# A change to a kernel

A Trainium2 kernel in raw Bass. Each change is traced through the code before it is run; then its result is given, and at the end why.

## The inputs

From the reference program:

~~~python
kernel_name = 'mk_rec_standalone_d1_rec_r8_1de338'
_drawn_inputs = setup_inputs
def setup_inputs(seed: int=0):
    np.random.seed(seed)
    _w = jnp.asarray
    def _rec_inputs():
        import jax
        import jax.numpy as jnp
        _rk = jax.random.key(seed)
        r_hist_items = -0.000161372 + 0.999968 * jax.random.normal(jax.random.fold_in(_rk, 1), (2048, 200, 128), jnp.float32)
        r_hist_mask = jax.random.bernoulli(jax.random.fold_in(_rk, 2), 0.5013, (2048, 200))
        r_hist_age_hours = jax.random.uniform(jax.random.fold_in(_rk, 3), (2048, 200), jnp.float32, 0.0, 168)
        r_hist_popularity = jax.random.uniform(jax.random.fold_in(_rk, 4), (2048, 200), jnp.float32, 0.0, 0.999999)
        return (r_hist_items, r_hist_mask, r_hist_age_hours, r_hist_popularity)
    r_hist_items, r_hist_mask, r_hist_age_hours, r_hist_popularity = _rec_inputs()
    def _L0_rec_setup():
        import jax, jax.numpy as jnp
        import numpy as np
        B, T, D = (512, 200, 128)
        K_SHORT = 5
        key = jax.random.key(seed)
        ks = jax.random.split(key, 8)
        hist_items = jax.random.normal(ks[0], (B, T, D), dtype=jnp.float32)
        hist_mask = jax.random.randint(ks[1], (B, T), 0, 2).astype(bool)
        hist_mask = hist_mask.at[:, 0].set(True)
        hist_age_hours = jax.random.uniform(ks[2], (B, T), dtype=jnp.float32) * 168.0
        hist_popularity = jax.random.uniform(ks[3], (B, T), dtype=jnp.float32)
        s = 1.0 / float(np.sqrt(D))
        Wq = jax.random.normal(ks[4], (D, D), dtype=jnp.float32) * s
        Wk = jax.random.normal(ks[5], (D, D), dtype=jnp.float32) * s
        Wv = jax.random.normal(ks[6], (D, D), dtype=jnp.float32) * s
        gate_w = jax.random.normal(ks[7], (1, 2), dtype=jnp.float32) * 0.5
        gate_b = jnp.zeros((1,), dtype=jnp.float32)
        ln_gamma = jnp.ones((D,), dtype=jnp.float32)
        ln_beta = jnp.zeros((D,), dtype=jnp.float32)
        decay_alpha = jnp.asarray(0.05, dtype=jnp.float32)
        return {'hist_items': hist_items, 'hist_mask': hist_mask, 'hist_age_hours': hist_age_hours, 'hist_popularity': hist_popularity, 'Wq': Wq, 'Wk': Wk, 'Wv': Wv, 'gate_w': gate_w, 'gate_b': gate_b, 'ln_gamma': ln_gamma, 'ln_beta': ln_beta, 'decay_alpha': decay_alpha}
    _L0_rec_all = _L0_rec_setup()
    _L0_rec_in = {k: v for k, v in _L0_rec_all.items() if k in ('Wq', 'Wk', 'Wv', 'gate_w', 'gate_b', 'ln_gamma', 'ln_beta', 'decay_alpha')}
    del _L0_rec_all
    return {'r_hist_items': r_hist_items, 'r_hist_mask': r_hist_mask, 'r_hist_age_hours': r_hist_age_hours, 'r_hist_popularity': r_hist_popularity, 'L0_rec_Wq': _L0_rec_in['Wq'], 'L0_rec_Wk': _L0_rec_in['Wk'], 'L0_rec_Wv': _L0_rec_in['Wv'], 'L0_rec_gate_w': _L0_rec_in['gate_w'], 'L0_rec_gate_b': _L0_rec_in['gate_b'], 'L0_rec_ln_gamma': _L0_rec_in['ln_gamma'], 'L0_rec_ln_beta': _L0_rec_in['ln_beta'], 'L0_rec_decay_alpha': _L0_rec_in['decay_alpha']}
def setup_inputs(seed=0):
    import zlib
    import numpy as np
    out = dict(_drawn_inputs(seed))
    spreads = {'L0_rec_ln_gamma': (1.0, 0.2), 'L0_rec_ln_beta': (0.0, 0.1)}
    factors = {'r_hist_popularity': 64.0, 'L0_rec_gate_w': 8.0}
    for name, (base, spread) in spreads.items():
        noise = np.random.default_rng([zlib.crc32(name.encode()), seed]).standard_normal(out[name].shape)
        drawn = base * np.exp(spread * noise) if base else spread * noise
        out[name] = jnp.asarray(drawn.astype(out[name].dtype))
    for name, factor in factors.items():
        out[name] = (out[name] * factor).astype(out[name].dtype)
    return out
~~~

## The kernel

This version passes the check below. Parts that the changes do not touch are left out, as marked.

~~~python
from contextlib import ExitStack
import concourse.bass as bass
from concourse import mybir
F32 = mybir.dt.float32
BF16 = mybir.dt.bfloat16
I32 = mybir.dt.int32
U8 = mybir.dt.uint8
ALU = mybir.AluOpType
ACT = mybir.ActivationFunctionType
AX_X = mybir.AxisListType.X
P = 128
USERS_PER_CHUNK = 16
CHUNKS = 4
PAIR = 2
STRIP = P // CHUNKS
GROUP = USERS_PER_CHUNK * CHUNKS
BLOCKS = P // USERS_PER_CHUNK
WINDOW = 5
X_SLOTS = 3
UNROLL = 6
TILE_RING = UNROLL // 2
FIRST_LOOP, LOOPS = 5, 4
MASKED = -1.0e30
HALVES = 2
SV = 13
SV_HALF = (SV + 1) // 2
class Step:
    def __init__(self, const, it=None, stride=UNROLL):
        self.const, self.it, self.stride = const, it, stride
    def __add__(self, n):
        return Step(self.const + n, self.it, self.stride)
    def __sub__(self, n):
        return self + -n
    def per(self, n):
        return Step(self.const // n, self.it, self.stride // n)
    def times(self, factor, plus=0):
        if self.it is None:
            return factor * self.const + plus
        return self.it * (factor * self.stride) + (factor * self.const + plus)
    def due(self, factor, plus=0):
        return self.it is not None or factor * self.const + plus > 0
    def inside(self, first, end):
        return self.it is not None or first <= self.const < end
def run_steps(eng, step, first, last):
    for i in range(first, FIRST_LOOP):
        step(Step(i))
    with eng.Fori(0, LOOPS) as it:
        for u in range(UNROLL):
            step(Step(FIRST_LOOP + u, it))
    for i in range(FIRST_LOOP + UNROLL * LOOPS, last + 1):
        step(Step(i))
def build(nc, items, mask, age, popularity, Wq, Wk, Wv, gate_w, gate_b, ln_gamma, ln_beta, decay_alpha, out):
    USERS, T, D = items.shape
    J = T // BLOCKS
    HALF = [0, (J + 1) // 2, J]
    GROUPS = USERS // GROUP
    TILES = USERS // P
    SP_ = J - SV
    SCALE = 1.0 / float(D) ** 0.5
    assert D == P and GROUPS >= FIRST_LOOP + UNROLL * LOOPS
    items_g = items.rearrange("(g c b) (t j) d -> g (b t) c (j d)", c=CHUNKS, b=USERS_PER_CHUNK, t=BLOCKS)
    rows = items.rearrange("u t d -> (u t) d")
# ... lines 63 to 67 left out
    with ctx:
        def sb(name, shape, dt=F32):
            return ctx.enter_context(nc.sbuf_tensor(name, shape, dt))
        def ps(name):
            return ctx.enter_context(nc.psum_tensor(name, [P, 512], F32))
        def sem(name):
            return ctx.enter_context(nc.semaphore(name))
# ... lines 75 to 104 left out
        row_base = sb("row_base", [P, 1])
        win_w = sb("win_w", [P, WINDOW])
        gate_win = [sb(f"gate_win{s}", [P, WINDOW]) for s in range(TILE_RING)]
        gate_long = [sb(f"gate_long{s}", [P, 1]) for s in range(TILE_RING)]
        row_idx = [sb(f"row_idx{s}", [P, 1], I32) for s in range(TILE_RING)]
        window = sb("window", [P, WINDOW, D])
        user = sb("user", [P, D])
        stats = sb("stats", [P, 6])
# ... lines 113 to 120 left out
        tiny = sb("tiny", [P, 2])
        qk = sb("qk", [P, D])
        wv_t = sb("wv_t", [P, D])
        gamma = sb("gamma", [P, D])
        beta = sb("beta", [P, D])
        gw = sb("gw", [P, 2])
        gb = sb("gb", [P, 1])
        alpha = sb("alpha", [P, 8])
        wq_sb, wk_sb, wv_sb = [products[0][:, n, :] for n in range(3)]
        sums_ps = [ps("sums_ps0"), ps("sums_ps1")]
        query_ps = [ps("query_ps0"), ps("query_ps1")]
        attn_ps = ps("attn_ps")
        turn_ps = ps("turn_ps")
        max_ps = ps("max_ps")
        val_ps = ps("val_ps")
        dens_ps = attn_ps[:, 0:PAIR * (D + 1)].rearrange("p (h w) -> p h w", h=PAIR)[:, :, D]
        mean_t_ps = turn_ps[:, 0:PAIR * USERS_PER_CHUNK]
        max_t_ps = max_ps[0:CHUNKS, 0:P]
        max_p_ps = max_ps[:, P:P + CHUNKS]
        attended_t_ps = val_ps[:, 0:P]
        long_ps = max_ps[:, P + CHUNKS:P + CHUNKS + D]
        x_loaded = [[sem(f"x_loaded{s}_{n}") for n in range(2 * HALVES)] for s in range(X_SLOTS)]
        x_free = sem("x_free")
        users_loaded = sem("users_loaded")
        consts_loaded = sem("consts_loaded")
        consts_built = sem("consts_built")
        consts_cast = sem("consts_cast")
        weights_ps = sem("weights_ps")
        weights_ready = sem("weights_ready")
        psum_cleared = sem("psum_cleared")
        alpha_v = sem("alpha_v")
        alpha_a = sem("alpha_a")
        mask_w_ready = sem("mask_w_ready")
        sums_ready = sem("sums_ready")
        sums_copied = sem("sums_copied")
        mean_turned = sem("mean_turned")
        mean_copied = sem("mean_copied")
        query_ready = sem("query_ready")
        query_copied = sem("query_copied")
        products_ready = sem("products_ready")
        scored_a = sem("scored_a")
# ... lines 162 to 208 left out
        def spread_count(k):
            return k.per(TILE_RING).times(16 * CHUNKS, 16 * CHUNKS)
        @block.sync
        def _(sp):
            def load_users(k):
                if k.due(2):
                    sp.wait_ge(ctx_sums, k.times(2))
                sp.sem_inc(held_sync, 1)
                if k.due(1):
                    sp.wait_ge(age_exp_ready, k.times(1))
                sp.sem_inc(held_sync, 1)
                at = k.times(1)
                sp.dma_start(mask_n[:, :], mask_t[at]).then_inc(users_loaded, 16)
                sp.dma_start(age_n[:, :], age_t[at]).then_inc(users_loaded, 16)
                sp.dma_start(pop_n[:, :], pop_t[at]).then_inc(users_loaded, 16)
            def load_rows(g, h):
                if g.due(2, h + 1 - 2 * X_SLOTS):
                    sp.wait_ge(x_free, g.times(2, h + 1 - 2 * X_SLOTS))
                sp.sem_inc(held_sync, 1)
                for q in range(HALVES):
                    sp.dma_start(x[g.const % X_SLOTS][:, PAIR * h:PAIR * (h + 1), HALF[q]:HALF[q + 1], :]
                                 .rearrange("p c j d -> p c (j d)"),
                                 items_g[g.times(1)][:, PAIR * h:PAIR * (h + 1), HALF[q] * D:HALF[q + 1] * D])\
                      .then_inc(x_loaded[g.const % X_SLOTS][HALVES * h + q], 16)
            def spread_logs(k, h):
                if h == 0:
                    sp.wait_ge(logs_summed, k.times(1, 1))
                    sp.sem_inc(held_sync, 1)
                    sp.wait_ge(scale_ready, k.times(1, 1))
                    sp.sem_inc(held_sync, 1)
                for c in range(CHUNKS):
                    first = (h * CHUNKS + c) * USERS_PER_CHUNK
                    sp.dma_start(logs_p[(2 * k.const + h) % UNROLL][:, c, :],
                                 logs_n[first:first + USERS_PER_CHUNK, :, :])\
                      .then_inc(logs_spread[k.const % TILE_RING][h], 16)
            def step(i):
                if i.const % 2 == 0 and i.inside(-2, GROUPS - 2):
                    load_users((i + 2).per(2))
                if i.inside(0, GROUPS):
                    load_rows(i, 0)
                if i.const % 2 == 1 and i.inside(-1, GROUPS - 1):
                    spread_logs((i + 1).per(2), 1)
                if i.inside(0, GROUPS):
                    load_rows(i, 1)
                if i.const % 2 == 0 and i.inside(-2, GROUPS - 2):
                    spread_logs((i + 2).per(2), 0)
            run_steps(sp, step, -2, GROUPS - 1)
        @block.gpsimd
        def _(pool):
            nc.gpsimd.memset(ident[:, :], 0.0).then_inc(consts_built, 1)
            nc.gpsimd.memset(pick[:, :, :], 0.0).then_inc(consts_built, 1)
            nc.gpsimd.memset(own[:, :], 1.0).then_inc(consts_built, 1)
            nc.gpsimd.memset(ones8[:, :], 1.0).then_inc(consts_built, 1)
            nc.gpsimd.memset(tiny[:, 0:1], 1e-12).then_inc(consts_built, 1)
            nc.gpsimd.memset(tiny[:, 1:2], 1e-5).then_inc(consts_built, 1)
            nc.gpsimd.iota(times_i, [[1, T]], base=0, channel_multiplier=0).then_inc(consts_built, 1)
            nc.gpsimd.iota(base_i[:, :], [[0, 1]], base=0, channel_multiplier=T).then_inc(consts_built, 1)
            pool.wait_ge(consts_built, 8)
            nc.gpsimd.affine_select(out=ident[:, :], in_=ident[:, :], compare_op=ALU.not_equal, fill=1.0, base=0,
                                    pattern=[[-1, P]], channel_multiplier=1).then_inc(consts_built, 1)
            nc.gpsimd.affine_select(out=own[:, :], in_=own[:, :], compare_op=ALU.is_ge, fill=0.0, base=0,
                                    pattern=[[-BLOCKS, USERS_PER_CHUNK]], channel_multiplier=1).then_inc(consts_built, 1)
# ... lines 271 to 277 left out
            nc.gpsimd.affine_select(out=own[:, :], in_=own[:, :], compare_op=ALU.is_ge, fill=0.0, base=BLOCKS - 1,
                                    pattern=[[BLOCKS, USERS_PER_CHUNK]], channel_multiplier=-1)\
                .then_inc(consts_built, 1)
            pool.wait_ge(weights_ps, 2)
            def multiply(g, c):
                pool.wait_ge(query_copied, g.times(2, c // PAIR + 1))
                if g.due(CHUNKS, c + 1 - 2):
                    pool.wait_ge(scored_a, g.times(CHUNKS, c + 1 - 2))
                nc.gpsimd.tensor_tensor(products[c % 2][:, :, :], x[g.const % X_SLOTS][:, c, SV:J, :],
                                        query_sb[c // PAIR][:, c % PAIR:c % PAIR + 1, :].to_broadcast([P, SP_, D]), ALU.mult)\
                    .then_inc(products_ready, 1)
            def mask_decay(k):
# ... lines 290 to 300 left out
            def sum_logs(k):
                pool.wait_ge(log_ready, k.times(1, 1))
                pool.wait_ge(penalty_ready, k.times(1, 1))
                nc.gpsimd.tensor_tensor(logs_n[:, :, 0:J], decay[:, :].rearrange("p (t j) -> p t j", t=BLOCKS),
                                        logs_n[:, :, 0:J], ALU.add)\
                    .then_inc(logs_summed, 1)
            def fetch_windows(k, first, end):
                if first == 0:
                    pool.wait_ge(row_idx_ready, k.times(1, 1))
                    if k.due(WINDOW + 1):
                        pool.wait_ge(short_sums, k.times(WINDOW + 1))
                    pool.sem_inc(held_gpsimd, 1)
                for w in range(first, end):
                    nc.gpsimd.indirect_dma_start(
                        out=window[:, w, :], out_offset=None, in_=rows[:, :],
                        in_offset=bass.IndirectOffsetOnAxis(ap=row_idx[k.const % TILE_RING][:, 0:1], axis=0),
                        element_offset=w * D).then_inc(window_loaded, 16)
            def step(i):
                even, odd = i.const % 2 == 0, i.const % 2 == 1
                fetch, kf = even and i.inside(4, GROUPS + 4), (i - 4).per(2)
                if even and i.inside(-2, GROUPS - 2):
                    sum_logs((i + 2).per(2))
                if (i - 1).inside(0, GROUPS):
                    multiply(i - 1, 2)
                if fetch:
                    fetch_windows(kf, 0, 2)
                if (i - 1).inside(0, GROUPS):
                    multiply(i - 1, 3)
                if fetch:
                    fetch_windows(kf, 2, 4)
                if i.inside(0, GROUPS):
                    multiply(i, 0)
                if odd and i.inside(-3, GROUPS - 3):
                    mask_decay((i + 3).per(2))
                if fetch:
                    fetch_windows(kf, 4, WINDOW)
                if i.inside(0, GROUPS):
                    multiply(i, 1)
            run_steps(pool, step, -3, GROUPS + 2)
        @block.scalar
        def _(act):
            nc.scalar.preload_act_table_set("natural_log_exp_and_others")
            act.dma_start(wq_sb, Wq).then_inc(consts_loaded, 16)
            act.dma_start(wk_sb, Wk).then_inc(consts_loaded, 16)
            act.dma_start(wv_sb, Wv).then_inc(consts_loaded, 16)
            act.dma_start(alpha[:, 0:1], decay_alpha.to_broadcast([P, 1])).then_inc(consts_loaded, 16)
            act.dma_start(gw[:, :], gate_w.to_broadcast([P, 2])).then_inc(consts_loaded, 16)
            act.dma_start(gb[:, :], gate_b.to_broadcast([P, 1])).then_inc(consts_loaded, 16)
            act.dma_start(gamma[:, :], ln_gamma.to_broadcast([P, D])).then_inc(consts_loaded, 16)
            act.dma_start(beta[:, :], ln_beta.to_broadcast([P, D])).then_inc(consts_loaded, 16)
            act.wait_ge(alpha_v, 2)
            nc.scalar.activation(alpha[:, 3:4], alpha[:, 2:3], ACT.Exp, scale=-1.0).then_inc(alpha_a, 1)
            act.wait_ge(alpha_a, 1)
            nc.scalar.activation(alpha[:, 4:5], alpha[:, 3:4], ACT.Ln, bias=1.0).then_inc(alpha_a, 1)
            act.wait_ge(alpha_v, 5)
            act.wait_ge(consts_built, 8)
            def exp_age(k):
                act.wait_ge(users_loaded, k.times(48, 48))
                if k.due(1):
                    act.wait_ge(logs_summed, k.times(1))
                nc.scalar.activation(decay[:, :], age_n[:, :], ACT.Exp, scale=alpha[:, 7:8]).then_inc(age_exp_ready, 1)
            def log_decay(k):
                act.wait_ge(decay_ready, k.times(1, 1))
                nc.scalar.activation(decay[:, :], decay[:, :], ACT.Ln, bias=tiny[:, 0:1]).then_inc(log_ready, 1)
            def exp_gate(k):
                act.wait_ge(gate_chain, k.times(5, 5))
                nc.scalar.activation(ez, abs_z, ACT.Exp, scale=-1.0).then_inc(gate_exp, 1)
            def sum_products(g, c, first, end):
                if first == 0:
                    act.wait_ge(products_ready, g.times(CHUNKS, c + 1))
                for j in range(first, end):
                    ins = nc.scalar.activation(products[c % 2][:, j, :], products[c % 2][:, j, :], ACT.Copy,
                                               accum_out=raw[g.const % 2][:, c, SV + j:SV + j + 1])
                if end == SP_:
                    ins.then_inc(scored_a, 1)
            def exponentials(g):
                act.wait_ge(shifted, g.times(1, 1))
                if g.due(1):
                    act.wait_ge(exp_sums_ready, g.times(1))
                if g.due(1):
                    act.wait_ge(attn_w_ready, g.times(1))
                nc.scalar.activation(exps[:, :, :], logits[:, :, :], ACT.Exp).then_inc(exps_ready, 1)
            def copy_attended(g):
                act.wait_ge(inv_den_ready, g.times(1, 1))
                if g.due(1):
                    act.wait_ge(attended_turned, g.times(1))
                for h in range(2):
                    ins = nc.scalar.activation(attended[:, h, :], attn_ps[:, (D + 1) * h:(D + 1) * h + D], ACT.Copy,
                                               scale=inv_den[:, h:h + 1])
                ins.then_inc(attended_ready, 1)
            def copy_attended_t(k):
                act.wait_ge(attended_turned, k.times(2, 2))
                if k.due(1):
                    act.wait_ge(long_ready, k.times(1))
                nc.scalar.activation(attended_t[:, :], attended_t_ps, ACT.Copy).then_inc(attended_copied, 1)
            def copy_sums(g, h):
                act.wait_ge(sums_ready, g.times(2, h + 1))
                if g.due(2, h):
                    act.wait_ge(mean_turned, g.times(2, h))
                nc.scalar.activation(sums_sb[:, :], sums_ps[h][:, 0:D], ACT.Copy).then_inc(sums_copied, 1)
            def copy_mean(g, h):
                act.wait_ge(mean_turned, g.times(2, h + 1))
                if g.due(2, h):
                    act.wait_ge(query_ready, g.times(2, h))
                nc.scalar.activation(mean_t[:, :, :], mean_t_ps.rearrange("p (b t) -> p b t", t=1)
                                     .to_broadcast([P, PAIR * USERS_PER_CHUNK, BLOCKS]), ACT.Copy)\
                    .then_inc(mean_copied, 1)
            def copy_query(g, h):
                if g.due(CHUNKS, PAIR * (h + 1) - CHUNKS):
                    act.wait_ge(products_ready, g.times(CHUNKS, PAIR * (h + 1) - CHUNKS))
                act.wait_ge(query_ready, g.times(2, h + 1))
                nc.scalar.activation(query_sb[h][:, :, :].rearrange("p c d -> p (c d)"), query_ps[h][:, 0:PAIR * D],
                                     ACT.Copy).then_inc(query_copied, 1)
            def inverse_deviation(k):
                act.wait_ge(stats_ready, k.times(2, 2))
                nc.scalar.activation(ln_var, mean_var1, ACT.Ln, bias=tiny[:, 1:2]).then_inc(ln_var_ready, 1)
                act.wait_ge(ln_var_ready, k.times(1, 1))
                nc.scalar.activation(rstd, ln_var, ACT.Exp, scale=-0.5).then_inc(rstd_ready, 1)
            def store(k):
                act.wait_ge(result_ready, k.times(1, 1))
                act.dma_start(out_t[k.times(1)], result[:, :]).then_inc(stored, 16)
            def step(i):
                even, odd = i.const % 2 == 0, i.const % 2 == 1
                load, behind = i.inside(0, GROUPS), (i - 1).inside(0, GROUPS)
                gates, kg = odd and i.inside(-1, GROUPS - 1), (i + 1).per(2)
                prepare, kp = odd and i.inside(-3, GROUPS - 3), (i + 3).per(2)
                finish, kf = odd and i.inside(5, GROUPS + 5), (i - 5).per(2)
                if even and i.inside(6, GROUPS + 6):
                    store((i - 6).per(2))
                if load:
                    copy_sums(i, 0)
                if behind:
                    sum_products(i - 1, 2, 0, 6)
                if load:
                    copy_mean(i, 0)
                if behind:
                    sum_products(i - 1, 2, 6, SP_)
                if load:
                    copy_query(i, 0)
                if even and i.inside(4, GROUPS + 4):
                    copy_attended_t((i - 4).per(2))
                if behind:
                    sum_products(i - 1, 3, 0, SP_)
                if gates:
                    exp_gate(kg)
                if finish:
                    inverse_deviation(kf)
                if prepare:
                    exp_age(kp)
                if load:
                    copy_sums(i, 1)
                    sum_products(i, 0, 0, 6)
                    copy_mean(i, 1)
                    sum_products(i, 0, 6, SP_)
                if prepare:
                    log_decay(kp)
                if load:
                    sum_products(i, 1, 0, 2)
                if behind:
                    exponentials(i - 1)
                if load:
                    copy_query(i, 1)
                    sum_products(i, 1, 2, SP_)
                if (i - 2).inside(0, GROUPS):
                    copy_attended(i - 2)
            run_steps(act, step, -3, GROUPS + 4)
            act.wait_ge(stored, 16 * TILES)
        @block.tensor
        def _(pe):
            pe.wait_ge(consts_loaded, 16 * 8)
            pe.wait_ge(consts_built, 13)
            pe.matmul(max_ps[:, 0:D], wq_sb, wk_sb, start=True, stop=True).then_inc(weights_ps, 1)
            pe.transpose(val_ps[:, 0:D], wv_sb, ident[:, :]).then_inc(weights_ps, 1)
            pe.wait_ge(weights_ready, 2)
            pe.wait_ge(psum_cleared, 4)
            def masked_sums(g, h, q):
                if q == 0:
                    pe.wait_ge(mask_w_ready, g.times(1, 1))
                    if g.due(2, h - 1):
                        pe.wait_ge(sums_copied, g.times(2, h - 1))
                pe.wait_ge(x_loaded[g.const % X_SLOTS][HALVES * h + q], g.per(X_SLOTS).times(16, 16))
                first, end = HALF[q], HALF[q + 1]
                for j in range(first, end):
                    for c in range(PAIR):
                        at = STRIP * (2 * c + j % 2)
# ... lines 486 to 490 left out
            def turn_sums(g, h):
                pe.wait_ge(sums_copied, g.times(2, h + 1))
                pe.matmul(mean_t_ps, sums_sb[:, :], pick[:, :, :].rearrange("p c b -> p (c b)"),
                          start=True, stop=True).then_inc(mean_turned, 1)
            def queries(g, h):
                pe.wait_ge(mean_copied, g.times(2, h + 1))
                if g.due(2 * CHUNKS, 2 * (PAIR * (h + 1) - CHUNKS)):
                    pe.wait_ge(scored_v, g.times(2 * CHUNKS, 2 * (PAIR * (h + 1) - CHUNKS)))
                for c in range(PAIR):
                    users = mean_t[:, USERS_PER_CHUNK * c:USERS_PER_CHUNK * (c + 1), :]
                    mm = pe.matmul(query_ps[h][:, D * c:D * (c + 1)], users.rearrange("p b t -> p (b t)"),
                                   qk[:, :], start=True, stop=True)
                mm.then_inc(query_ready, 1)
            def turn_maxes(g):
                pe.wait_ge(maxes_ready, g.times(1, 1))
                pe.transpose(max_t_ps, maxes[:, :], ident[:, :]).then_inc(maxes_turned, 1)
            def spread_gmax(g):
                pe.wait_ge(gmax_ready, g.times(2, 2))
                pe.matmul(max_p_ps, gmax_wide[:, :, :].rearrange("c b t -> c (b t)"),
                          ident[0:CHUNKS, 0:CHUNKS], start=True, stop=True).then_inc(gmax_spread, 1)
            def attention_sums(g, h, first, end):
                if h == 0 and first == 0:
                    pe.wait_ge(attn_w_ready, g.times(1, 1))
                    if g.due(1):
# ... lines 515 to 533 left out
            def turn_attended(g):
                pe.wait_ge(attended_ready, g.times(1, 1))
                if g.per(2).due(1):
                    pe.wait_ge(attended_copied, g.per(2).times(1))
                for h in range(2):
                    at = GROUP * (g.const % 2) + PAIR * USERS_PER_CHUNK * h
# ... lines 540 to 542 left out
            def project_values(k):
                pe.wait_ge(attended_copied, k.times(1, 1))
                pe.wait_ge(shifted, k.times(2, 4 if (k + 1).inside(0, TILES) else 2))
                pe.matmul(long_ps, attended_t[:, :], wv_t[:, :], start=True, stop=True).then_inc(long_ready, 1)
            def step(i):
                load, attend, g = i.inside(0, GROUPS), (i - 2).inside(0, GROUPS), i - 2
                if i.const % 2 == 1 and i.inside(5, GROUPS + 5):
                    project_values((i - 5).per(2))
                if load:
                    masked_sums(i, 0, 0)
                    masked_sums(i, 0, 1)
                if attend:
                    attention_sums(g, 0, 0, 8)
                if load:
                    turn_sums(i, 0)
                if attend:
                    attention_sums(g, 0, 8, J)
                if load:
                    queries(i, 0)
                if (i - 3).inside(0, GROUPS):
                    turn_attended(i - 3)
                if load:
                    masked_sums(i, 1, 0)
                    masked_sums(i, 1, 1)
                if attend:
                    attention_sums(g, 1, 0, 8)
                if load:
                    turn_sums(i, 1)
                if attend:
                    attention_sums(g, 1, 8, 16)
                if (i - 1).inside(0, GROUPS):
                    turn_maxes(i - 1)
                if attend:
                    attention_sums(g, 1, 16, J)
                    softmax_denominators(g)
                if (i - 1).inside(0, GROUPS):
                    spread_gmax(i - 1)
                if load:
                    queries(i, 1)
            run_steps(pe, step, 0, GROUPS + 3)
        @block.vector
        def _(dve):
            for bank in (sums_ps[0], sums_ps[1], attn_ps):
                nc.vector.memset(bank[:, :], 0.0).then_inc(psum_cleared, 1)
            dve.wait_ge(psum_cleared, 3)
            nc.vector.memset(dens_ps, 1.0).then_inc(psum_cleared, 1)
            dve.wait_ge(consts_built, 8)
            nc.vector.tensor_copy(times[:, :], times_i).then_inc(consts_cast, 1)
            nc.vector.tensor_copy(row_base[:, :], base_i[:, :]).then_inc(consts_cast, 1)
            dve.wait_ge(consts_loaded, 16 * 8)
            nc.vector.tensor_scalar(alpha[:, 1:2], alpha[:, 0:1], -1.0, None, ALU.mult).then_inc(alpha_v, 1)
            dve.wait_ge(alpha_v, 1)
            nc.vector.tensor_tensor(alpha[:, 2:3], alpha[:, 0:1], alpha[:, 1:2], ALU.max).then_inc(alpha_v, 1)
            nc.vector.tensor_scalar(alpha[:, 5:6], alpha[:, 0:1], 0.0, None, ALU.max).then_inc(alpha_v, 1)
            dve.wait_ge(alpha_v, 3)
            dve.wait_ge(alpha_a, 2)
            nc.vector.tensor_tensor(alpha[:, 6:7], alpha[:, 5:6], alpha[:, 4:5], ALU.add).then_inc(alpha_v, 1)
            dve.wait_ge(alpha_v, 4)
            nc.vector.tensor_scalar(alpha[:, 7:8], alpha[:, 6:7], 1e-6, -1.0, ALU.add, ALU.mult).then_inc(alpha_v, 1)
            dve.wait_ge(weights_ps, 2)
            nc.vector.tensor_copy(qk[:, :], max_ps[:, 0:D]).then_inc(weights_ready, 1)
            nc.vector.tensor_copy(wv_t[:, :], val_ps[:, 0:D]).then_inc(weights_ready, 1)
            dve.wait_ge(consts_cast, 2)
            def build_mask_weights(g):
                k = g.per(2)
                dve.wait_ge(logs_spread[k.const % TILE_RING][g.const % 2], spread_count(k))
                if g.due(2, -2):
                    dve.wait_ge(sums_ready, g.times(2, -2))
                logs = logs_p[g.const % UNROLL]
                for c in range(CHUNKS):
                    w = nc.vector.scalar_tensor_tensor(
                        out=mask_w[g.const % 2][:, c, :, :],
                        in0=logs[:, c, 0:J].rearrange("p (j b) -> p j b", b=1).to_broadcast([P, J, USERS_PER_CHUNK]),
                        scalar=MASKED / 2,
                        in1=own[:, :].rearrange("p (j b) -> p j b", j=1).to_broadcast([P, J, USERS_PER_CHUNK]),
                        op0=ALU.is_gt, op1=ALU.mult)
                w.then_inc(mask_w_ready, 1)
            def score(g, c, first, end):
                h = c // PAIR
                if first == 0 and c % PAIR == 0:
                    dve.wait_ge(query_copied, g.times(2, h + 1))
                for j in range(first, end):
                    if j in (0, SV_HALF):
                        if g.due(2 * CHUNKS, 2 * c - 1 + (j > 0)):
                            dve.wait_ge(scored_v, g.times(2 * CHUNKS, 2 * c - 1 + (j > 0)))
                    ins = nc.vector.tensor_tensor_reduce(
                        unused_v[:, j, :], x[g.const % X_SLOTS][:, c, j, :], query_ps[h][:, D * (c % PAIR):D * (c % PAIR + 1)],
                        1.0, 0.0, ALU.mult, ALU.add, raw[g.const % 2][:, c, j:j + 1])
                    if j in (SV_HALF - 1, SV - 1):
                        ins.then_inc(scored_v, 1)
            def scale_logits(g):
# ... lines 634 to 638 left out
                nc.vector.tensor_tensor(logits[:, :, :], raw[g.const % 2][:, :, :],
                                        logs[:, :, J:J + 1].to_broadcast([P, CHUNKS, J]), ALU.mult)\
                    .then_inc(logits_scaled, 1)
            def add_logs(g):
                dve.wait_ge(logits_scaled, g.times(1, 1))
                nc.vector.tensor_tensor(logits[:, :, :], logits[:, :, :], logs_p[g.const % UNROLL][:, :, 0:J], ALU.add)\
                    .then_inc(logits_ready, 1)
            def partition_maxes(g):
                dve.wait_ge(logits_ready, g.times(1, 1))
                nc.vector.tensor_reduce(maxes[:, :], logits[:, :, :], AX_X, ALU.max).then_inc(maxes_ready, 1)
            def user_maxes(g):
                dve.wait_ge(maxes_turned, g.times(1, 1))
                nc.vector.tensor_reduce(gmax[:, :], max_t_ps.rearrange("c (b t) -> c b t", t=BLOCKS), AX_X, ALU.max)\
                    .then_inc(gmax_ready, 1)
            def widen_maxes(g):
                dve.wait_ge(gmax_ready, g.times(2, 1))
                nc.vector.tensor_copy(gmax_wide[:, :, :], gmax[:, :].rearrange("c (b t) -> c b t", t=1)
                                      .to_broadcast([CHUNKS, USERS_PER_CHUNK, BLOCKS])).then_inc(gmax_ready, 1)
            def shift(g):
                dve.wait_ge(gmax_spread, g.times(1, 1))
                nc.vector.tensor_tensor(logits[:, :, :], logits[:, :, :],
                                        max_p_ps.rearrange("p (c j) -> p c j", j=1).to_broadcast([P, CHUNKS, J]),
                                        ALU.subtract).then_inc(shifted, 1)
            def build_attention_weights(g):
                dve.wait_ge(exps_ready, g.times(1, 1))
                if g.due(2):
                    dve.wait_ge(x_free, g.times(2))
                nc.vector.tensor_tensor(
                    attn_w[:, :, :, :].rearrange("p c j b -> p (c j) b"),
                    exps[:, :, :].rearrange("p c (j b) -> p (c j) b", b=1).to_broadcast([P, CHUNKS * J, USERS_PER_CHUNK]),
                    own[:, :].rearrange("p (j b) -> p j b", j=1).to_broadcast([P, CHUNKS * J, USERS_PER_CHUNK]),
                    ALU.mult).then_inc(attn_w_ready, 1)
                if g.due(1):
                    dve.wait_ge(attn_sums_ready, g.times(1))
                nc.vector.tensor_reduce(exp_sums[:, :], exps[:, :, :], AX_X, ALU.add).then_inc(exp_sums_ready, 1)
            def invert_denominators(g):
                dve.wait_ge(attn_sums_ready, g.times(1, 1))
                if g.due(1):
                    dve.wait_ge(attended_ready, g.times(1))
                nc.vector.reciprocal(inv_den[:, :], dens_ps).then_inc(inv_den_ready, 1)
            def count_masks(k):
                dve.wait_ge(users_loaded, k.times(48, 48))
                if k.due(1):
                    dve.wait_ge(decay_ready, k.times(1))
                if k.due(1):
                    dve.wait_ge(penalty_ready, k.times(1))
                nc.vector.tensor_scalar(maskf[:, :], mask_n[:, :], 1.0, None, ALU.mult, ALU.add, accum_out=cnt)\
                    .then_inc(maskf_ready, 1)
            def start_scale(k):
                dve.wait_ge(maskf_ready, k.times(1, 1))
                nc.vector.tensor_scalar(cnt_eps, cnt, 1e-6, None, ALU.add).then_inc(scale_chain, 1)
            def invert_scale(k):
                dve.wait_ge(scale_chain, k.times(2, 1))
                nc.vector.reciprocal(inv_eps, cnt_eps).then_inc(scale_chain, 1)
            def place_scale(k):
                dve.wait_ge(scale_chain, k.times(2, 2))
                kk = k - 1
                if kk.inside(0, TILES):
                    dve.wait_ge(logs_spread[kk.const % TILE_RING][0], spread_count(kk))
                    dve.wait_ge(logs_spread[kk.const % TILE_RING][1], spread_count(kk))
                nc.vector.tensor_scalar(logs_n[:, :, J], ones8[:, :], inv_eps, SCALE, ALU.mult, ALU.mult)\
                    .then_inc(scale_ready, 1)
            def bound_counts(k):
                dve.wait_ge(maskf_ready, k.times(1, 1))
                nc.vector.tensor_scalar(cnt1, cnt, 1.0, None, ALU.max).then_inc(user_counts, 1)
                nc.vector.tensor_scalar(cnt_min, cnt, 1.0, None, ALU.min).then_inc(user_counts, 1)
            def invert_counts(k):
                dve.wait_ge(user_counts, k.times(2, 2))
                nc.vector.tensor_scalar(denom, cnt1, float(WINDOW), None, ALU.min).then_inc(user_derived, 1)
                nc.vector.reciprocal(inv_min, cnt_min).then_inc(user_derived, 1)
                nc.vector.tensor_scalar(below[:, :], times[:, :], cnt1, None, ALU.is_lt).then_inc(user_windows, 1)
            def place_windows(k):
                dve.wait_ge(user_derived, k.times(2, 2))
                nc.vector.tensor_tensor(start, cnt1, denom, ALU.subtract).then_inc(user_windows, 1)
                nc.vector.reciprocal(inv_denom, denom).then_inc(user_windows, 1)
            def window_weights(k):
                dve.wait_ge(user_windows, k.times(4, 3))
                if k.due(1):
                    dve.wait_ge(row_base_moved, k.times(1))
                if k.due(16 * WINDOW, 16 * WINDOW * (1 - TILE_RING)):
                    dve.wait_ge(window_loaded, k.times(16 * WINDOW, 16 * WINDOW * (1 - TILE_RING)))
                nc.vector.tensor_tensor(row_idx[k.const % TILE_RING][:, :], start, row_base[:, :], ALU.add)\
                    .then_inc(row_idx_ready, 1)
                nc.vector.tensor_scalar(win_w[:, :], times[:, 0:WINDOW], denom, inv_denom, ALU.is_lt, ALU.mult)\
                    .then_inc(user_windows, 1)
                nc.vector.scalar_tensor_tensor(out=below[:, :], in0=times[:, :], scalar=start, in1=below[:, :],
                                               op0=ALU.is_ge, op1=ALU.mult).then_inc(lastk_ready, 1)
            def window_sums(k):
                dve.wait_ge(row_idx_ready, k.times(1, 1))
                nc.vector.tensor_scalar(row_base[:, :], row_base[:, :], float(P * T), None, ALU.add)\
                    .then_inc(row_base_moved, 1)
                dve.wait_ge(lastk_ready, k.times(1, 1))
# ... lines 731 to 735 left out
            def gate_logit_pop(k):
                dve.wait_ge(ctx_sums, k.times(2, 2))
                nc.vector.tensor_scalar(z1, pop_sum, gw[:, 0:1], None, ALU.mult).then_inc(gate_chain, 1)
            def gate_logit_age(k):
                dve.wait_ge(gate_chain, k.times(5, 1))
                nc.vector.scalar_tensor_tensor(out=z2, in0=age_sum, scalar=gw[:, 1:2], in1=z1, op0=ALU.mult,
                                               op1=ALU.add).then_inc(gate_chain, 1)
            def gate_logit(k):
                dve.wait_ge(gate_chain, k.times(5, 2))
                nc.vector.tensor_scalar(z, z2, inv_denom, gb[:, 0:1], ALU.mult, ALU.add).then_inc(gate_chain, 1)
            def gate_magnitude(k):
                dve.wait_ge(gate_chain, k.times(5, 3))
                nc.vector.scalar_tensor_tensor(out=abs_z, in0=z, scalar=-1.0, in1=z, op0=ALU.mult, op1=ALU.max)\
                    .then_inc(gate_chain, 1)
                nc.vector.tensor_scalar(positive, z, 0.0, None, ALU.is_ge).then_inc(gate_chain, 1)
            def gate_denominator(k):
                dve.wait_ge(gate_exp, k.times(1, 1))
                nc.vector.tensor_scalar(e1, ez, 1.0, None, ALU.add).then_inc(gate_tail, 1)
            def gate_large(k):
                dve.wait_ge(gate_tail, k.times(6, 1))
                nc.vector.reciprocal(large, e1).then_inc(gate_tail, 1)
            def gate_small(k):
                dve.wait_ge(gate_tail, k.times(6, 2))
                nc.vector.tensor_tensor(small, ez, large, ALU.mult).then_inc(gate_tail, 1)
            def gate_gap(k):
                dve.wait_ge(gate_tail, k.times(6, 3))
                nc.vector.tensor_tensor(gap, large, small, ALU.subtract).then_inc(gate_tail, 1)
            def gate_value(k):
                dve.wait_ge(gate_tail, k.times(6, 4))
                nc.vector.scalar_tensor_tensor(out=gate, in0=gap, scalar=positive, in1=small, op0=ALU.mult,
                                               op1=ALU.add).then_inc(gate_tail, 1)
            def gate_rest(k):
                dve.wait_ge(gate_tail, k.times(6, 5))
                nc.vector.tensor_scalar(omg, gate, -1.0, 1.0, ALU.mult, ALU.add).then_inc(gate_tail, 1)
            def gate_weights(k):
                dve.wait_ge(user_windows, k.times(4, 4))
                nc.vector.tensor_scalar(gate_win[k.const % TILE_RING][:, :], win_w[:, :], gate, None, ALU.mult)\
                    .then_inc(gates_ready, 1)
                dve.wait_ge(gate_tail, k.times(6, 6))
                nc.vector.tensor_tensor(gate_long[k.const % TILE_RING][:, :], omg, inv_min, ALU.mult)\
                    .then_inc(gates_ready, 1)
            def short_term(k, w):
                if w == 0:
                    dve.wait_ge(window_loaded, k.times(16 * WINDOW, 16 * WINDOW))
                    dve.wait_ge(gates_ready, k.times(2, 2))
                    nc.vector.tensor_scalar(user[:, :], window[:, 0, :], gate_win[k.const % TILE_RING][:, 0:1], None,
                                            ALU.mult).then_inc(short_sums, 1)
                else:
                    dve.wait_ge(short_sums, k.times(WINDOW + 1, w))
                    nc.vector.scalar_tensor_tensor(out=user[:, :], in0=window[:, w, :],
                                                   scalar=gate_win[k.const % TILE_RING][:, w:w + 1], in1=user[:, :],
                                                   op0=ALU.mult, op1=ALU.add).then_inc(short_sums, 1)
            def add_long_term(k):
                dve.wait_ge(long_ready, k.times(1, 1))
                dve.wait_ge(short_sums, k.times(WINDOW + 1, WINDOW))
                nc.vector.scalar_tensor_tensor(out=user[:, :], in0=long_ps, scalar=gate_long[k.const % TILE_RING][:, 0:1],
                                               in1=user[:, :], op0=ALU.mult, op1=ALU.add).then_inc(short_sums, 1)
            def measure(k):
                dve.wait_ge(short_sums, k.times(WINDOW + 1, WINDOW + 1))
                nc.vector.bn_stats(stats[:, :], user[:, :]).then_inc(stats_ready, 1)
            def measure_all(k):
                dve.wait_ge(stats_ready, k.times(2, 1))
                dve.sem_inc(held_vector, 1)
                nc.vector.bn_aggr(mean_var, stats[:, :]).then_inc(stats_ready, 1)
            def normalise(k):
                dve.wait_ge(rstd_ready, k.times(1, 1))
                if k.due(16):
                    dve.wait_ge(stored, k.times(16))
                nc.vector.tensor_scalar(result[:, :], user[:, :], mean_var0, rstd, ALU.subtract, ALU.mult)\
                    .then_inc(normed_ready, 1)
            def scale_normed(k):
                dve.wait_ge(normed_ready, k.times(2, 1))
                nc.vector.tensor_tensor(result[:, :], result[:, :], gamma[:, :], ALU.mult).then_inc(normed_ready, 1)
            def add_beta(k):
                dve.wait_ge(normed_ready, k.times(2, 2))
                nc.vector.tensor_tensor(result[:, :], result[:, :], beta[:, :], ALU.add).then_inc(result_ready, 1)
            def step(i):
                g, d, odd = i - 1, i - 1, i.const % 2 == 1
                behind, ahead = g.inside(0, GROUPS), i.inside(0, GROUPS)
                logs, kl = not odd and i.inside(-2, GROUPS - 2), (i + 2).per(2)
                prepare, kp = odd and i.inside(-3, GROUPS - 3), (i + 3).per(2)
                gates, kg = odd and i.inside(-1, GROUPS - 1), (i + 1).per(2)
                finish, kf = odd and i.inside(5, GROUPS + 5), (i - 5).per(2)
                def part(c, first, end):
                    if c >= PAIR and behind:
                        score(g, c, first, end)
                    if c < PAIR and ahead:
                        score(i, c, first, end)
                part(2, 0, 2)
                if logs:
                    bound_counts(kl)
                if gates:
                    window_weights(kg)
                part(2, 2, 5)
                if gates:
                    window_sums(kg)
                if logs:
                    invert_counts(kl)
                if finish:
                    short_term(kf, 0)
                part(2, 5, 8)
                if logs:
                    place_windows(kl)
                if finish:
                    short_term(kf, 1)
                part(2, 8, 11)
                if finish:
                    short_term(kf, 2)
                part(2, 11, SV)
                part(3, 0, 2)
                if finish:
                    short_term(kf, 3)
                part(3, 2, 5)
                if gates:
                    gate_logit_pop(kg)
                if finish:
                    short_term(kf, 4)
                part(3, 5, 8)
                if gates:
                    gate_logit_age(kg)
                if finish:
                    add_long_term(kf)
                part(3, 8, 11)
                if gates:
                    gate_logit(kg)
                if finish:
                    measure(kf)
                part(3, 11, SV)
                if gates:
                    gate_magnitude(kg)
                if finish:
                    measure_all(kf)
                if prepare:
                    count_masks(kp)
                part(0, 0, 2)
                if (i + 1).inside(0, GROUPS):
                    build_mask_weights(i + 1)
                if prepare:
                    start_scale(kp)
                part(0, 2, 5)
                if prepare:
                    invert_scale(kp)
                if behind:
                    scale_logits(d)
                part(0, 5, 7)
                if prepare:
                    place_scale(kp)
                if behind:
                    add_logs(d)
                part(0, 7, 9)
                if behind:
                    partition_maxes(d)
                if finish:
                    normalise(kf)
                part(0, 9, SV)
                if behind:
                    user_maxes(d)
                if finish:
                    scale_normed(kf)
                if gates:
                    gate_denominator(kg)
# ... lines 897 to 899 left out
                if finish:
                    add_beta(kf)
                if gates:
                    gate_large(kg)
# ... lines 904 to 923 left out
                part(1, 11, SV)
            run_steps(dve, step, -3, GROUPS + 3)
_INS = ["r_hist_items", "r_hist_mask", "r_hist_age_hours", "r_hist_popularity", "L0_rec_Wq", "L0_rec_Wk",
        "L0_rec_Wv", "L0_rec_gate_w", "L0_rec_gate_b", "L0_rec_ln_gamma", "L0_rec_ln_beta", "L0_rec_decay_alpha"]
def kernel(**inputs):
# ... lines 929 to 933 left out
    for name in _INS:
# ... lines 935 to 938 left out
        args.append(nc.dram_tensor(f"in_{name}_dram", a.shape, mybir.dt.from_np(a.dtype), kind="ExternalInput").ap())
    users, _, dims = inputs["r_hist_items"].shape
    out = nc.dram_tensor("out_0_dram", (users, dims), F32, kind="ExternalOutput").ap()
# ... lines 942 to 945 left out
~~~

## The check

Each version is built for the chip and then run in the instruction-level simulator with its race detector on. The run must end, and the outputs must be finite and agree with the reference within bounds. A version can fail by a data race, a semaphore race, a deadlock, NaN or inf, wrong values, a read of memory that it has not written, or a refusal by the build. The simulator fills memory that was never written with NaN and refuses most reads of bytes that still belong to an earlier tile.

## Change 1, to the kernel above

~~~diff
--- before.py
+++ after.py
@@ -143,6 +143,7 @@
         x_free = sem("x_free")
         users_loaded = sem("users_loaded")
         consts_loaded = sem("consts_loaded")
+        alpha_loaded = sem("alpha_loaded")
         consts_built = sem("consts_built")
         consts_cast = sem("consts_cast")
         weights_ps = sem("weights_ps")
@@ -242,17 +243,20 @@
                                  logs_n[first:first + USERS_PER_CHUNK, :, :])\
                       .then_inc(logs_spread[k.const % TILE_RING][h], 16)
             def step(i):
-                if i.const % 2 == 0 and i.inside(-2, GROUPS - 2):
-                    load_users((i + 2).per(2))
-                if i.inside(0, GROUPS):
-                    load_rows(i, 0)
-                if i.const % 2 == 1 and i.inside(-1, GROUPS - 1):
+                even, odd = i.const % 2 == 0, i.const % 2 == 1
+                if odd and i.inside(-1, GROUPS - 3):
+                    load_users((i + 3).per(2))
+                if even and i.inside(-2, GROUPS - 2):
+                    spread_logs((i + 2).per(2), 0)
+                if i.inside(0, GROUPS - 1):
+                    load_rows(i + 1, 0)
+                if odd and i.inside(-1, GROUPS - 1):
                     spread_logs((i + 1).per(2), 1)
-                if i.inside(0, GROUPS):
-                    load_rows(i, 1)
-                if i.const % 2 == 0 and i.inside(-2, GROUPS - 2):
-                    spread_logs((i + 2).per(2), 0)
-            run_steps(sp, step, -2, GROUPS - 1)
+                if i.inside(-1, GROUPS - 1):
+                    load_rows(i + 1, 1)
+            load_users(Step(0))
+            load_rows(Step(0), 0)
+            run_steps(sp, step, -2, GROUPS - 2)
         @block.gpsimd
         def _(pool):
             nc.gpsimd.memset(ident[:, :], 0.0).then_inc(consts_built, 1)
@@ -317,7 +321,7 @@
                         element_offset=w * D).then_inc(window_loaded, 16)
             def step(i):
                 even, odd = i.const % 2 == 0, i.const % 2 == 1
-                fetch, kf = even and i.inside(4, GROUPS + 4), (i - 4).per(2)
+                fetch, kf = even and i.inside(4, GROUPS), (i - 4).per(2)
                 if even and i.inside(-2, GROUPS - 2):
                     sum_logs((i + 2).per(2))
                 if (i - 1).inside(0, GROUPS):
@@ -336,14 +340,16 @@
                     fetch_windows(kf, 4, WINDOW)
                 if i.inside(0, GROUPS):
                     multiply(i, 1)
+                if even and not fetch and i.inside(4, GROUPS + 4):
+                    fetch_windows(kf, 0, WINDOW)
             run_steps(pool, step, -3, GROUPS + 2)
         @block.scalar
         def _(act):
             nc.scalar.preload_act_table_set("natural_log_exp_and_others")
+            act.dma_start(alpha[:, 0:1], decay_alpha.to_broadcast([P, 1])).then_inc(alpha_loaded, 16)
             act.dma_start(wq_sb, Wq).then_inc(consts_loaded, 16)
             act.dma_start(wk_sb, Wk).then_inc(consts_loaded, 16)
             act.dma_start(wv_sb, Wv).then_inc(consts_loaded, 16)
-            act.dma_start(alpha[:, 0:1], decay_alpha.to_broadcast([P, 1])).then_inc(consts_loaded, 16)
             act.dma_start(gw[:, :], gate_w.to_broadcast([P, 2])).then_inc(consts_loaded, 16)
             act.dma_start(gb[:, :], gate_b.to_broadcast([P, 1])).then_inc(consts_loaded, 16)
             act.dma_start(gamma[:, :], ln_gamma.to_broadcast([P, D])).then_inc(consts_loaded, 16)
@@ -467,7 +473,7 @@
             act.wait_ge(stored, 16 * TILES)
         @block.tensor
         def _(pe):
-            pe.wait_ge(consts_loaded, 16 * 8)
+            pe.wait_ge(consts_loaded, 16 * 7)
             pe.wait_ge(consts_built, 13)
             pe.matmul(max_ps[:, 0:D], wq_sb, wk_sb, start=True, stop=True).then_inc(weights_ps, 1)
             pe.transpose(val_ps[:, 0:D], wv_sb, ident[:, :]).then_inc(weights_ps, 1)
@@ -589,7 +595,7 @@
             dve.wait_ge(consts_built, 8)
             nc.vector.tensor_copy(times[:, :], times_i).then_inc(consts_cast, 1)
             nc.vector.tensor_copy(row_base[:, :], base_i[:, :]).then_inc(consts_cast, 1)
-            dve.wait_ge(consts_loaded, 16 * 8)
+            dve.wait_ge(alpha_loaded, 16)
             nc.vector.tensor_scalar(alpha[:, 1:2], alpha[:, 0:1], -1.0, None, ALU.mult).then_inc(alpha_v, 1)
             dve.wait_ge(alpha_v, 1)
             nc.vector.tensor_tensor(alpha[:, 2:3], alpha[:, 0:1], alpha[:, 1:2], ALU.max).then_inc(alpha_v, 1)
@@ -599,9 +605,6 @@
             nc.vector.tensor_tensor(alpha[:, 6:7], alpha[:, 5:6], alpha[:, 4:5], ALU.add).then_inc(alpha_v, 1)
             dve.wait_ge(alpha_v, 4)
             nc.vector.tensor_scalar(alpha[:, 7:8], alpha[:, 6:7], 1e-6, -1.0, ALU.add, ALU.mult).then_inc(alpha_v, 1)
-            dve.wait_ge(weights_ps, 2)
-            nc.vector.tensor_copy(qk[:, :], max_ps[:, 0:D]).then_inc(weights_ready, 1)
-            nc.vector.tensor_copy(wv_t[:, :], val_ps[:, 0:D]).then_inc(weights_ready, 1)
             dve.wait_ge(consts_cast, 2)
             def build_mask_weights(g):
                 k = g.per(2)
@@ -676,6 +679,11 @@
                 if g.due(1):
                     dve.wait_ge(attended_ready, g.times(1))
                 nc.vector.reciprocal(inv_den[:, :], dens_ps).then_inc(inv_den_ready, 1)
+            def copy_weights():
+                dve.wait_ge(consts_loaded, 16 * 7)
+                dve.wait_ge(weights_ps, 2)
+                nc.vector.tensor_copy(qk[:, :], max_ps[:, 0:D]).then_inc(weights_ready, 1)
+                nc.vector.tensor_copy(wv_t[:, :], val_ps[:, 0:D]).then_inc(weights_ready, 1)
             def count_masks(k):
                 dve.wait_ge(users_loaded, k.times(48, 48))
                 if k.due(1):
@@ -821,6 +829,8 @@
                         score(g, c, first, end)
                     if c < PAIR and ahead:
                         score(i, c, first, end)
+                if i.it is None and i.const == -2:
+                    copy_weights()
                 part(2, 0, 2)
                 if logs:
                     bound_counts(kl)
@@ -865,11 +875,11 @@
                     gate_magnitude(kg)
                 if finish:
                     measure_all(kf)
+                if (i + 1).inside(0, GROUPS):
+                    build_mask_weights(i + 1)
                 if prepare:
                     count_masks(kp)
                 part(0, 0, 2)
-                if (i + 1).inside(0, GROUPS):
-                    build_mask_weights(i + 1)
                 if prepare:
                     start_scale(kp)
                 part(0, 2, 5)
~~~

### Trace

**1. Inventory of the diff.**
- A new semaphore `alpha_loaded` is added.
- Sync: `load_users(Step(0))` and `load_rows(Step(0), 0)` are hoisted. The step now issues users k at i=2k-3 and rows i+1, and it ends at GROUPS-2. It touches `mask_n/age_n/pop_n`, `x`, `logs_p`, `logs_spread`, `x_loaded`.
- Pool: for i ≥ GROUPS, `fetch_windows` moves to the end of the step (`window`, `window_loaded`).
- ACT: the alpha DMA goes first, on its own semaphore.
- PE: the constant wait becomes 16*7.
- DVE: the preamble waits `alpha_loaded`. The `qk`/`wv_t` copies become `copy_weights()` at i=-2. `build_mask_weights` moves before `count_masks` and `part(0, 0, 2)`.

**2. Sync trip ranges.** GROUPS = 2048/64 = 32, TILES = 16, J = 25. `run_steps(sp, step, -2, 30)` runs -2..4, the loop 5..28, then 29 and 30.
- Users: k=0 is hoisted. Odd i from -1 to 27 gives k = 1..15, and at i=29 `inside(-1, 29)` is false. That is sixteen tiles, each once.
- Spread half 0: even i -2..28 gives k 0..15, and i=30 is refused by `inside(-2, 30)`. Half 1: odd i -1..29 gives k 0..15.
- Rows half 0: g=0 is hoisted, and i 0..30 gives g 1..31. Half 1: i -1..30 gives g 0..31.
- In the loop `inside` is always true, and i ≤ 28 lies within every range. `i + 3` at odd constants 5, 7, 9 is 8, 10, 12, so `per(2)` is exact with stride 3. `g.const % X_SLOTS` holds because the stride 6 is a multiple of 3.

Every load occurs once.

**3. Does the start deadlock?** Sync issues users 0 and rows (0,0), then `spread_logs(0,0)` waits `logs_summed` 1 and `scale_ready` 1. DVE step -3 runs `count_masks(0)` on `users_loaded` 48, then the scale chain; `place_scale(0)` has kk=-1 and skips the spread waits. `sum_logs(0)` is on Pool at step -2. Neither needs x. Sync step -1 then waits `ctx_sums` 2, from `window_sums(0)` in DVE step -1. That comes before `build_mask_weights(0)` and before `count_masks(1)` (which waits 96). So users 1 can issue, followed by spread (0,1) and rows (0,1). `place_scale(1)` waits for spread (0,1) later in the same DVE step. No cycle forms.

**4. Does the middle deadlock?** The tight order is sync step 2k-1: users k+1, rows (2k,0), spread (k,1), rows (2k,1). `place_scale(k+1)` in DVE step 2k-1 waits spread (k,1), which now sits behind the waits of two loads.
- Users k+1 waits `ctx_sums` 2k+2, from `window_sums(k)`, early in DVE step 2k-1 and before `place_scale`. It also waits `age_exp_ready` k+1, from ACT step 2k-3.
- Rows (2k,0) wait `x_free` 4k-5, which is attention group 2k-3 half 0, in PE step 2k-1.

For k=2, rows (4,0) wait `x_free` 3 while DVE step 3 holds at `place_scale(3)`. PE step 3 runs `masked_sums(3,0)` first, on `mask_w_ready` 4 built in DVE step 2. Then comes `turn_sums(3,0)`, on ACT's `copy_sums(3,0)` near the head of its step, and attention group 1, whose weights belong to DVE step 2. Its `project_values` waits `shifted` 2k-2, also from step 2k-2. The printed parts need nothing after `place_scale` in DVE step 2k-1. Part of `attention_sums` and the DVE step is left out, but those lines are unchanged. For k=1, rows (2,0) have no due wait (4-5 = -1). For k=15, users 16 does not exist and rows (30,0) wait 55, group 27 half 0, by the same argument. The chain is acyclic.

**5. Can users k+1 overwrite live inputs?** The two waits are the old ones and cover the `age_n` exponential and the window sums. A Pool reader in the partly hidden `mask_decay` is a question: formerly spread (k,0) preceded users k+1, with `logs_summed` k+1. In the new order spread (k,0) is at sync step 2k-2, still before users k+1 at 2k-1, and its `sp.wait_ge(logs_summed, k.times(1, 1))` still stands. Mixed counts on `users_loaded` are not possible: the next three DMAs go out only after `ctx_sums`, which depends on the previous 48.

**6. Rows one step earlier.** `load_rows` keeps `sp.wait_ge(x_free, g.times(2, h + 1 - 2 * X_SLOTS))`. For g=3, h=0 that is 1, meaning attention group 0 half 0 has finished. Attention follows exps, logits and `raw`, hence the scores and Pool products that read that slot. The hidden `scale_logits` waits are unchanged. `x_loaded` per slot, half and quarter has one DMA in flight, since reuse waits for consumption.

**7. `logs_p` reuse.** Spread (k,h) overwrites the slot of group 2k+h-6. It follows `scale_ready` k+1, from DVE step 2k-3, while the last reader, `add_logs(2k-5)`, ran in DVE step 2k-4. VectorE is a strict FIFO in the Trainium skill's PSUM page. Half 1 goes out after half 0 and inherits the wait. `logs_n` is rewritten by `place_scale` only after both halves' full counts of 64 each; a later issue of half 1 only delays that. `mask_decay`'s own wait is not visible and is unedited.

**8. Constants.** Seven DMAs remain on `consts_loaded`: wq, wk, wv, gw, gb, gamma, beta = 112 = 16*7. Alpha raises `alpha_loaded` to 16 before `alpha[:, 0:1]` is read. The full count means that data has landed, as the skill's DMA page says.

**9. What the moved weight wait carried.** The old preamble's `weights_ps` 2 also implied `consts_built` 13, hence a finished `own`, and `consts_loaded` covered gw, gb, gamma, beta. Before `copy_weights` only DVE step -3 runs, using `mask_n`, `cnt` and `ones8`; the last is covered by `consts_built` 8. `own` is first read in step -1 and `gw` in step -1, both after `copy_weights`. PE waits `weights_ready` 2 before rewriting `max_ps` or `val_ps`. PE's first products need only the constants, so DVE waiting at -2 is met. The condition `i.it is None and i.const == -2` holds once. Pool waits `weights_ps` before overwriting `products[0]`, where wq lives.

**10. `build_mask_weights` earlier.** At i=2k-2 it needs spread (k-1,1), issued at sync step 2k-3, behind rows (2k-2,0), which wait on PE step 2k-3. `sums_ready` 4k-4 is also PE step 2k-3. At odd i=2k-3 it needs spread (k-1,0) from sync step 2k-4, before users k is required. Both waits inside the function travel with it, and `mask_w` reuse stays guarded by `sums_ready`.

**11. Pool tail.** `fetch` covers i=4..30 (kf 0..13). The new branch covers 32 and 34 (kf 14, 15) with `first == 0`, so `row_idx_ready` and `short_sums` are waited. DVE reads them at steps 33 and 35, the latter being GROUPS+3, the last step. Multiplies of group 31 ahead of fetch 14 need only ACT's `scored_a`, which does not wait for the windows of fetch 14.

**12. Weighing.** No fault was reached. The riskiest place is sync's spread (k,1) behind rows (2k,0) and users k+1. The chain is closed by `window_sums(kg)` preceding `place_scale(kp)` and by attention group 2k-3 using weights from the earlier DVE step. Some DVE step and attention lines are unseen. The forecast is that it passes.

Verdict before the run: it passes the check (chance of passing: 86 in 100).

### Result

The version passed the check.

## Why change 1 passed

A near version deadlocked:

~~~text
DeadlockException: Deadlock detected!
simulate(): machine quiescent with 40 timeline(s) still parked — deadlock:
  Core 0: SP waits for PE, PE waits for ACT, ACT waits for SP.
  The program has branches, so an instruction said to be still to come may never run.
  Core 0: SP is stuck at I-138 (EventSemaphore, just before kernel.py:230): x_free (Sem112) is 3 and must be >= 4. PE I-3016 (Matmult, kernel.py:526) would add 1
~~~

From that version to this one:

~~~diff
--- before.py
+++ after.py
@@ -245,4 +245,6 @@
             def step(i):
                 even, odd = i.const % 2 == 0, i.const % 2 == 1
+                if odd and i.inside(-1, GROUPS - 3):
+                    load_users((i + 3).per(2))
                 if even and i.inside(-2, GROUPS - 2):
                     spread_logs((i + 2).per(2), 0)
@@ -253,6 +255,4 @@
                 if i.inside(-1, GROUPS - 1):
                     load_rows(i + 1, 1)
-                if odd and i.inside(-1, GROUPS - 3):
-                    load_users((i + 3).per(2))
             load_users(Step(0))
             load_rows(Step(0), 0)
~~~

The fragile place is where sync issues `load_users((i + 3).per(2))`. At sync step 3 it issues users 3, and it stands before `load_rows(i + 1, 1)`. That row load needs x_free 2*4+2-6 = 4, group 1's second attention half, which PE finishes in its step 3. Before it can finish, PE passes `turn_sums(i, 1)`, which waits for `copy_sums(3, 1)` on ACT. ACT runs `exp_age(3)` before that copy, and `exp_age` waits `users_loaded` 192, the fourth user tile.

The near version placed `load_users` after `load_rows(i + 1, 1)`. SP then holds at x_free 3, needing 4. PE waits for ACT, ACT waits for SP's unissued loads: the printed cycle. The message names the x_free wait and the three engines; the ACT and PE waits are the likely ones, read from the code.

Here users 3 needs only `ctx_sums` 6, from `window_sums(2)` early in DVE step 3, and `age_exp_ready` 3, from ACT step 1. Neither depends on x_free 4, so ACT proceeds and PE frees the slot. The deciding rule comes from the code: a queue held at a wait issues nothing behind it, so the loads that the freeing chain consumes must stand before that wait.

On a chip. No chip run of this version is shown, and a pass in the simulator leaves that open.

The trace in hindsight. The forecast was right. Step 4 decided it, and its counts recompute: rows (2k,0) need x_free 4k-5, users k+1 need `ctx_sums` 2k+2. It followed only the half-0 row wait. It never worked out the half-1 wait, 4k-4, nor ACT's `exp_age(k+1)` standing before `copy_sums(2k-1, 1)`, which makes the order of users and rows decisive. Step 12 therefore calls spread (k,1) the riskiest place, while the near version broke at rows (4,1). One clause of step 11 is false: the multiplies of group 31 do not need only `scored_a`, since `multiply` also waits for `query_copied`, which ACT raises after PE's `query_ready`. Neither wait depends on fetch 14, so its conclusion stands. 

Steps 4, 5, 6 and 12 lean partly on left-out lines of `attention_sums`, `mask_decay`, `scale_logits` and the DVE step. The result settles their doubts for the simulator only.

To carry over. When loads are reordered on one issuing queue, take every slot-free wait, second halves included, and list what the freeing engines wait for first. Any load in that chain must be issued before the wait.
